# A change to a kernel

A Trainium2 kernel in Tile for eight cores. Each change is traced through the code before it is run; then its result is given, and at the end why.

## The inputs

From the reference program:

~~~python
kernel_name = 'mk_decoder_preln_d1_seqx_r4_f9f6ab'
~~~

The reference program's inputs, by name, type and shape, before any split over the cores:

~~~text
x: bfloat16 [8, 256, 256]
ctx_1024: bfloat16 [8, 256, 256]
L0_attn_Wq: bfloat16 [256, 256]
L0_attn_bq: bfloat16 [256]
L0_attn_Wk: bfloat16 [256, 256]
L0_attn_bk: bfloat16 [256]
L0_attn_Wv: bfloat16 [256, 256]
L0_attn_bv: bfloat16 [256]
L0_attn_Wo: bfloat16 [256, 256]
L0_attn_bo: bfloat16 [256]
L0_xattn_Wq: bfloat16 [256, 256]
L0_xattn_Wk: bfloat16 [256, 256]
L0_xattn_Wv: bfloat16 [256, 256]
L0_xattn_Wfc: bfloat16 [256, 256]
L0_ffn_gamma: bfloat16 [256]
L0_ffn_beta: bfloat16 [256]
L0_ffn_Wg: bfloat16 [8, 256]
L0_ffn_W1: bfloat16 [8, 256, 1024]
L0_ffn_b1: bfloat16 [8, 1024]
L0_ffn_W2: bfloat16 [8, 1024, 256]
L0_ffn_b2: bfloat16 [8, 256]
~~~

## The kernel

This version passes the check below.

~~~python
import numpy as np
import ml_dtypes
from concourse import bass, mybir
from concourse.libnrt import TRN2_NUM_CORES_PER_NODE as NODE
from concourse.libnrt import PhysicalAddress, get_dma_mask_from_physical, logical_to_physical_core_id
from concourse.kernels.custom_comms.operand import DstId, remote_transfer
F32 = mybir.dt.float32
BF = mybir.dt.bfloat16
I32 = mybir.dt.int32
U32 = mybir.dt.uint32
AF = mybir.ActivationFunctionType
OP = mybir.AluOpType
AX = mybir.AxisListType
ET = mybir.EngineType
P = 128
EPS = 1e-5
W = 256
def input_shard_spec():
    ax = ("core_a", "core_b", "hbm")
    return {"x": (ax, None, None), "ctx_1024": (ax, None, None)}
def kernel(tc, ins, outs):
    nc = tc.nc
    with (
        tc.sbuf_pool(name="sb", bufs=1) as sb,
        tc.sbuf_pool(name="rot", bufs=4) as rot,
        tc.psum_pool(name="ps", bufs=6) as ps,
    ):
        body(tc, nc, ins, outs[0], sb, rot, ps)
def body(tc, nc, ins, out, sb, rot, ps):
    V, S, G, T, SY = nc.vector, nc.scalar, nc.gpsimd, nc.tensor, nc.sync
    g = lambda n: ins["L0_" + n]
    cb_ = np.zeros((P, 392), np.float32)
    cb_[:, 0:128] = np.eye(128)
    cb_[:, 128:256] = np.kron(np.eye(8), np.ones((16, 16)))
    cb_[:, 256:264] = np.kron(np.eye(8), np.ones((16, 1)))
    cb_[:, 264:392] = np.triu(np.ones((128, 128)), 1)
    cdram = nc.inline_tensor(cb_.astype(ml_dtypes.bfloat16), name="consts_bf")
    def bank(dt=F32, shape=None):
        return ps.tile(shape or [P, 512], dt, name="bank", tag="bank")
    def ld(eng, name, shape, src, dt=BF):
        t = sb.tile(shape, dt, name=name)
        eng.dma_start(out=t[:], in_=src)
        return t
    nat = lambda ap: ap.rearrange("(t p) d -> p t d", p=P)
    row = lambda ap: ap.rearrange("(o d) -> o d", o=1)
    S.preload_act_table_set("natural_log_exp_and_others")
    pid = nc.partition_id()
    with tc.manual_schedule():
        def ldT(name, src):
            t = sb.tile([P, 2, 256], BF, name=name)
            SY.dma_start_transpose(out=t[:], in_=src)
            return t
        xs = ld(SY, "xs", [P, 2, 256], nat(ins["x"][0, :, :]))
        cst = ld(S, "cst", [P, 392], cdram[:, :])
        ident, ltri = cst[:, 0:128], cst[:, 264:392]
        wk_n = ld(SY, "wk_n", [P, 2, 256], nat(g("attn_Wk")[:, :]))
        wv_n = ld(SY, "wv_n", [P, 2, 256], nat(g("attn_Wv")[:, :]))
        wq_n = ld(SY, "wq_n", [P, 2, 256], nat(g("attn_Wq")[:, :]))
        cx = ld(SY, "cx", [P, 2, 256], nat(ins["ctx_1024"][0, :, :]))
        wkv = sb.tile([P, 2, 2, 256], BF, name="wkv")
        SY.dma_start(out=wkv[:, :, 0, :], in_=nat(g("xattn_Wk")[:, :]))
        SY.dma_start(out=wkv[:, :, 1, :], in_=nat(g("xattn_Wv")[:, :]))
        wo_n = ld(SY, "wo_n", [P, 2, 256], nat(g("attn_Wo")[:, :]))
        woT = ldT("woT", g("attn_Wo")[:, :])
        qm = sb.tile([P, 2, 256], BF, name="qm")
        SY.dma_start(out=qm[:], in_=nat(g("xattn_Wq")[:, :]))
        wfc = sb.tile([P, 2, 272], BF, name="wfc")
        SY.dma_start(out=wfc[:, :, 0:256], in_=nat(g("xattn_Wfc")[:, :]))
        ones = sb.tile([P, 512], BF, name="ones")
        V.memset(ones[:], 1.0)
        brow = sb.tile([P, 4, 256], BF, name="brow")
        V.memset(brow[:], 0.0)
        vin = sb.tile([P, 256], BF, name="vin")
        V.memset(vin[:], 0.0)
        b2n = sb.tile([P, 256], BF, name="b2n")
        V.memset(b2n[:], 0.0)
        b1t = sb.tile([P, 8, P], BF, name="b1t")
        V.memset(b1t[:], 0.0)
        def brow_ld(i, n):
            G.dma_start(out=brow[0:1, i, :], in_=row(g(n)[:]))
        brow_ld(0, "attn_bk")
        brow_ld(2, "attn_bv")
        brow_ld(1, "attn_bq")
        w1 = [sb.tile([P, 2, 1024], BF, name=f"w1_{e}") for e in range(8)]
        w2 = [sb.tile([P, 8, 256], BF, name=f"w2_{e}") for e in range(8)]
        def w2_ld(e, fs):
            SY.dma_start(out=w2[e][:, fs, :], in_=g("ffn_W2")[e, :, :].rearrange("(k p) d -> p k d", p=P)[:, fs, :])
        for e in range(8):
            SY.dma_start(out=w1[e][:], in_=g("ffn_W1")[e, :, :].rearrange("(k p) f -> p k f", p=P))
            if e > 0:
                w2_ld(e - 1, slice(0, 8))
        w2_ld(7, slice(0, 4))
        w2_ld(7, slice(4, 8))
        onef = sb.tile([P, P], F32, name="onef")
        V.memset(onef[:], 1.0)
        ye = [sb.tile([P, 2, W], BF, name=f"ye{i}") for i in range(2)]
        yT = sb.tile([P, 2, 512 + W], BF, name="yT")
        hh = [sb.tile([P, 8, W], BF, name=f"hh{i}") for i in range(2)]
        every = sb.tile([P, 8, 512], BF, name="every")
        fsel = sb.tile([P, 8, W], BF, name="fsel")
        def warm(n):
            pw = bank()
            for _ in range(n):
                T.matmul(pw[:], ones[:, 0:P], ones[:], start=True, stop=True)
        def T2(name, w=256, dt=BF):
            return sb.tile([P, 2, w], dt, name=name)
        mhalf = sb.tile([P, 2], F32, name="mhalf")
        G.memset(mhalf[:], -0.5)
        def cb(name, val):
            t = sb.tile([P, 1], F32, name=name)
            V.memset(t[:], float(val))
            return t[:]
        LN16 = float(0.5 * np.log(65536.0))
        c_eps, c_eps10, c_den = cb("c_eps", EPS), cb("c_eps10", 1e-10 / 1.00001), cb("c_den", 1e-6)
        def rsq(dst, src, bias, tag):
            l = rot.tile(list(src.shape), F32, name="l", tag="rsq" + tag)
            S.activation(l[:], src, AF.Ln, bias=bias)
            S.activation(dst, l[:], AF.Exp, scale=-0.5)
        def transp(src):
            pt = bank(BF, [P, 2, 256])
            for t in range(2):
                for k in range(2):
                    T.transpose(pt[:, k, t * P:(t + 1) * P], src[:, t, k * P:(k + 1) * P], ident)
            return pt
        warm(6)
        mv = sb.tile([P, 2, 2], F32, name="mv")
        rstd = sb.tile([P, 2], F32, name="rstd")
        h, xc = T2("h"), T2("xc")
        hT = sb.tile([P, 2, 2, P], BF, name="hT")
        wkT = T2("wkT")
        sts = []
        for t in range(2):
            st = rot.tile([P, 6], F32, name="st")
            V.bn_stats(st[:], xs[:, t, :])
            sts.append(st)
        for t in range(2):
            V.bn_aggr(mv[:, t, :], sts[t][:])
        rsq(rstd[:], mv[:, :, 1], c_eps, "a")
        brow_ld(3, "attn_bo")
        G.dma_start(out=vin[0:8, :], in_=g("ffn_Wg")[:, :])
        G.dma_start(out=vin[8:9, :], in_=row(g("ffn_gamma")[:]))
        G.dma_start(out=vin[9:10, :], in_=row(g("ffn_beta")[:]))
        G.dma_start(out=b2n[0:8, :], in_=g("ffn_b2")[:, :])
        G.dma_start(out=b1t[0:8, :, :], in_=g("ffn_b1")[:, :].rearrange("e (k f) -> k e f", f=P))
        for t in range(2):
            V.tensor_scalar(xc[:, t, :], xs[:, t, :], mv[:, t, 0:1], None, OP.subtract)
        wqT, wvT, cT = T2("wqT"), T2("wvT"), T2("cT")
        pt = transp(wk_n)
        S.copy(wkT[:], pt[:])
        ptv = transp(wv_n)
        for t in range(2):
            V.tensor_scalar(h[:, t, :], xc[:, t, :], rstd[:, t:t + 1], None, OP.mult)
        for t in range(2):
            ph_ = bank(BF, [P, 2, P])
            for k in range(2):
                T.transpose(ph_[:, k, :], h[:, t, k * P:(k + 1) * P], ident)
            (V.tensor_copy if t == 0 else S.copy)(hT[:, t, :, :], ph_[:])
        S.copy(wvT[:], ptv[:])
        pt = transp(wq_n)
        V.tensor_copy(wqT[:], pt[:])
        small = ps.tile([P, 256], F32, name="small", tag="small", bufs=1)
        iota = sb.tile([P, W], BF, name="iota")
        G.iota(iota[:], pattern=[[1, W]], base=1, channel_multiplier=0, allow_small_or_imprecise_dtypes=True)
        o1 = ones[:, 0:P]
        kr, ke, vs, qr, qe = T2("kr"), T2("ke"), T2("vs"), T2("qr"), T2("qe")
        m_ = sb.tile([P, 256], F32, name="phi_m")
        r_ = sb.tile([P, 256], F32, name="phi_r")
        rq = T2("phi_q", dt=F32)
        pk = []
        for t in range(2):
            pk.append(bank())
            for k in range(2):
                T.matmul(pk[t][:, 0:256], hT[:, t, k, :], wkT[:, k, :], start=(k == 0), stop=False)
            T.matmul(pk[t][:, 0:256], o1, brow[:, 0, :], start=False, stop=True)
        ptc = transp(cx)
        pv = [bank(F32, [P, 256]) for _ in range(2)]
        for t in range(2):
            for k in range(2):
                T.matmul(pv[t][:], hT[:, t, k, :], wvT[:, k, :], start=(k == 0), stop=False)
            T.matmul(pv[t][:], o1, brow[:, 2, :], start=False, stop=True)
        for k in range(2):
            for c in range(2):
                T.matmul(small[:, k:k + 1], wo_n[:, c, k * P:(k + 1) * P], ones[:, 0:1], start=(c == 0), stop=(c == 1))
        pq = [bank(F32, [P, 256]) for _ in range(2)]
        for m in range(2):
            for k in range(2):
                T.matmul(pq[m][:], wqT[:, k, m * P:(m + 1) * P], hT[:, :, k, :], start=(k == 0), stop=False)
            T.matmul(pq[m][:], brow[:, 1, m * P:(m + 1) * P], ones[:, 0:256], start=False, stop=True)
        wom = sb.tile([P, 2], F32, name="wom")
        boc, bocc = sb.tile([P, 2], F32, name="boc"), sb.tile([P, 2], F32, name="bocc")
        cols = sb.tile([P, 2, 10], F32, name="cols")
        V.tensor_scalar(m_[:], pk[0][:, 0:256], 0.0, None, OP.min)
        S.activation(r_[:], pk[1][:, 0:256], AF.Relu, scale=-1.0)
        V.tensor_scalar(kr[:, 0, :], pk[0][:, 0:256], 0.0, None, OP.max)
        S.activation(ke[:, 0, :], m_[:], AF.Exp)
        S.activation(ke[:, 1, :], r_[:], AF.Exp, scale=-1.0)
        V.tensor_scalar(kr[:, 1, :], pk[1][:, 0:256], 0.0, None, OP.max)
        V.tensor_copy(vs[:, 0, :], pv[0][:])
        S.copy(vs[:, 1, :], pv[1][:])
        V.tensor_copy(cT[:], ptc[:])
        for m in range(2):
            S.activation(rq[:, m, :], pq[m][:], AF.Relu, scale=-1.0)
        for m in range(2):
            S.activation(qe[:, m, :], rq[:, m, :], AF.Exp, scale=-1.0)
        V.tensor_scalar(wom[:], small[:, 0:2], 1.0 / 256, None, OP.mult)
        V.tensor_scalar(qr[:, 0, :], pq[0][:], 0.0, None, OP.max)
        S.activation(qr[:, 1, :], pq[1][:], AF.Relu)
        bob = sb.tile([P, 2], BF, name="bob")
        wocT = T2("wocT")
        G.tensor_scalar(wocT[:, 0, :], woT[:, 0, :], wom[:, 0:1], None, OP.subtract)
        kvm, kz = T2("kvm", P), T2("kz", P)
        pz = ps.tile([P, 2, P], F32, name="pz", tag="acc", bufs=1)
        kparts = [(x, t) for t in range(2) for x in (kr, ke)]
        for m in range(2):
            for i, (x, t) in enumerate(kparts):
                T.matmul(small[:, 44 + m:45 + m], x[:, t, m * P:(m + 1) * P], ones[:, 0:1], start=(i == 0), stop=(i == 3))
        zs = sb.tile([P, 2], F32, name="zs")
        V.tensor_copy(zs[:], small[:, 44:46])
        mask = cst[:, 128:256]
        for m in range(2):
            V.tensor_scalar(kz[:, m, :], mask, zs[:, m:m + 1], None, OP.mult)
        for m in range(2):
            mm = slice(m * P, (m + 1) * P)
            for i, (x, t) in enumerate(kparts):
                T.matmul(pz[:, m, :], x[:, t, mm], vs[:, t, mm], start=(i == 0), stop=(i == 3))
        for k in range(2):
            T.matmul(small[:, 16 + k * 10:26 + k * 10], vin[:, k * P:(k + 1) * P], ident[:, 0:10], start=True, stop=True)
            T.matmul(small[:, 36 + k:37 + k], brow[:, 3, k * P:(k + 1) * P], ident[:, 0:1], start=True, stop=True)
        V.tensor_copy(cols[:], small[:, 16:36].rearrange("p (k e) -> p k e", k=2))
        V.tensor_copy(boc[:], small[:, 36:38])
        V.tensor_copy(bob[:], boc[:])
        wfT = T2("wfT")
        ptf = transp(wfc)
        S.copy(wfT[:], ptf[:])
        pd = bank(F32, [P, 2, 256])
        for m in range(2):
            for x in (qe, qr):
                T.matmul(pd[:, m, :], kz[:, m, :], x[:, m, :], start=(x is qe), stop=(x is qr))
        den, rd = T2("den", dt=F32), T2("rd", dt=F32)
        for m in range(2):
            S.activation(den[:, m, :], pd[:, m, :], AF.Ln, bias=c_den)
        for m in range(2):
            S.activation(rd[:, m, :], den[:, m, :], AF.Exp, scale=-1.0)
        for m in range(2):
            V.tensor_tensor(kvm[:, m, :], pz[:, m, :], mask, OP.mult)
        gam = sb.tile([P, 2], F32, name="gam")
        gb = sb.tile([P, 2, 17], F32, name="gb")
        G.memset(gb[:, :, 8:9], -1.0 / 4096)
        G.tensor_scalar(gam[:], cols[:, :, 8], float(1.00001 ** -0.5), None, OP.mult)
        bet = cols[:, :, 9]
        for k in range(2):
            G.tensor_scalar(gb[:, k, 0:8], cols[:, k, 0:8], gam[:, k:k + 1], None, OP.mult)
            G.tensor_scalar(gb[:, k, 9:17], cols[:, k, 0:8], cols[:, k, 9:10], None, OP.mult)
        pc = [bank(), None]
        def ctx_kv(t):
            for k in range(2):
                T.matmul(pc[t][:], cT[:, k, t * P:(t + 1) * P], wkv[:, k, :, :].rearrange("p a b -> p (a b)"), start=(k == 0), stop=(k == 1))
        ctx_kv(0)
        pn = bank(F32, [P, 2, 256])
        for m in range(2):
            for x in (qe, qr):
                T.matmul(pn[:, m, :], kvm[:, m, :], x[:, m, :], start=(x is qe), stop=(x is qr))
        for k in range(2):
            T.matmul(small[:, 40:41], o1, bob[:, k:k + 1], start=(k == 0), stop=(k == 1))
        pc[1] = bank()
        ctx_kv(1)
        nk = sb.tile([P, 2], F32, name="nk")
        nkm = sb.tile([P, 2], F32, name="nkm")
        rk = sb.tile([P, 2], BF, name="rk")
        vvs = [rot.tile([P, 256], F32, name="vv") for _ in range(2)]
        V.tensor_copy(vvs[0][:], pc[0][:, 256:512])
        for t in range(2):
            junk = rot.tile([P, 256], F32, name="junk")
            S.activation(junk[:], pc[t][:, 0:256], AF.Square, accum_out=nk[:, t:t + 1])
        S.copy(vvs[1][:], pc[1][:, 256:512])
        oT, prod = T2("oT"), T2("prod")
        gT = sb.tile([P, 2, 2, 17], BF, name="gT")
        V.tensor_scalar(wocT[:, 1, :], woT[:, 1, :], wom[:, 1:2], None, OP.subtract)
        V.scalar_tensor_tensor(bocc[:], small[:, 40:41].to_broadcast([P, 2]), -1.0 / 256, boc[:], OP.mult, OP.add)
        for m in range(2):
            V.tensor_tensor(oT[:, m, :], pn[:, m, :], rd[:, m, :], OP.mult)
        V.tensor_copy(gT[:, 0, :, :], gb[:])
        V.tensor_tensor(gT[:, 1, :, :], gb[:], gT[:, 0, :, :], OP.subtract)
        xT, xsq = T2("x1cT"), T2("xsq")
        pxs = []
        for c in range(2):
            px = bank()
            for t in range(2):
                T.matmul(px[:, t * P:(t + 1) * P], xc[:, t, c * P:(c + 1) * P], ident, start=(t == 0), stop=False, skip_group_check=True)
            pxs.append(px)
        pa = [ps.tile([P, 256], F32, name="pa", tag="acc", bufs=1), None]
        def y1_part(t):
            T.matmul(pa[t][:], ident, xs[:, t, :], start=True, stop=False, skip_group_check=True)
            T.matmul(pa[t][:], ident, cx[:, t, :], start=False, stop=False, skip_group_check=True)
            T.matmul(pa[t][:], o1, brow[:, 3, :], start=False, stop=False, skip_group_check=True)
        def y1_attn(t):
            for m in range(2):
                T.matmul(pa[t][:], oT[:, m, t * P:(t + 1) * P], woT[:, m, :], start=False, stop=(m == 1), skip_group_check=True)
        for m in range(2):
            for c in range(2):
                T.matmul(pxs[c][:, 0:256], wocT[:, m, c * P:(c + 1) * P], oT[:, m, :], start=False, stop=(m == 1), skip_group_check=True)
        y1_part(0)
        gsb = sb.tile([P, 8], F32, name="gsb")
        cbias = sb.tile([P, 8], F32, name="cbias")
        for j in range(2):
            for k in range(2):
                T.matmul(small[:, 48:65], o1, gT[:, j, k, :], start=(j + k == 0), stop=(j + k == 2))
        for m in range(2):
            for j in range(2):
                for k in range(2):
                    T.matmul(small[:, 66 + m * 9:75 + m * 9], wfT[:, k, m * P:(m + 1) * P], gT[:, j, k, 0:9], start=(j + k == 0), stop=(j + k == 2))
        for k in range(2):
            T.matmul(small[:, 208 + k * 8:216 + k * 8], b2n[:, k * P:(k + 1) * P], ident[:, 0:8], start=True, stop=True)
        for y in ye:
            G.memset(y[:], 0.0)
        G.tensor_scalar(nkm[:], nk[:], 1e-24, None, OP.max)
        G.tensor_tensor(rk[:], nkm[:], mhalf[:], OP.pow)
        V.tensor_scalar(xT[:, 0, :], pxs[0][:, 0:256], bocc[:, 0:1], None, OP.add)
        S.activation(xT[:, 1, :], pxs[1][:, 0:256], AF.Identity, bias=bocc[:, 1:2])
        V.tensor_tensor(prod[:, 0, :], pc[0][:, 0:256], vvs[0][:], OP.mult)
        V.tensor_tensor(prod[:, 1, :], pc[1][:, 0:256], vvs[1][:], OP.mult)
        V.tensor_tensor(xsq[:, 0, :], xT[:, 0, :], xT[:, 0, :], OP.mult)
        S.activation(xsq[:, 1, :], xT[:, 1, :], AF.Square)
        x2 = T2("x2", dt=F32)
        y1 = T2("y1", dt=F32)
        z = T2("z")
        mv2 = sb.tile([P, 2, 2], F32, name="mv2")
        nq = sb.tile([P, 2], F32, name="nq")
        rn = sb.tile([P, 2], F32, name="rn")
        s2 = sb.tile([P, 2], F32, name="s2")
        s3 = sb.tile([P, 2], F32, name="s3")
        lg = T2("lg", 8, F32)
        r0 = T2("r0", 9, F32)
        poq = [bank() for _ in range(2)]
        qsq, qk = T2("qsq"), T2("qk")
        for m in range(2):
            for c in range(2):
                T.matmul(poq[m][:, 0:256], qm[:, c, m * P:(m + 1) * P], xT[:, c, :], start=(c == 0), stop=(c == 1))
        for m in range(2):
            S.activation(qsq[:, m, :], poq[m][:, 0:256], AF.Square)
        for m in range(2):
            for t in range(2):
                T.matmul(pxs[0][:, 260 + m:261 + m], prod[:, t, m * P:(m + 1) * P], rk[:, t:t + 1], start=(t == 0), stop=(t == 1))
        V.tensor_copy(wfc[:, :, 256:265], small[:, 66:84].rearrange("p (m e) -> p m e", m=2))
        V.tensor_scalar(gsb[:], small[:, 48:56], 16.0, None, OP.mult)
        kvc = sb.tile([P, 2], F32, name="kvc")
        V.tensor_copy(kvc[:], pxs[0][:, 260:262])
        for u in range(2):
            for c in range(2):
                T.matmul(pxs[1][:, 256 + u:257 + u], xsq[:, c, u * P:(u + 1) * P], ones[:, 0:1], start=(c == 0), stop=(c == 1))
        ve1 = sb.tile([P, 2], F32, name="ve1")
        V.tensor_copy(cbias[:], small[:, 57:65])
        V.tensor_scalar(ve1[:], pxs[1][:, 256:258], 1.0 / 256, EPS, OP.mult, OP.add)
        V.tensor_scalar(qk[:, 0, :], poq[0][:, 0:256], kvc[:, 0:1], None, OP.mult)
        S.activation(qk[:, 1, :], poq[1][:, 0:256], AF.Copy, scale=kvc[:, 1:2])
        y1_attn(0)
        for u in range(2):
            for m in range(2):
                T.matmul(pxs[0][:, 256 + u:257 + u], qsq[:, m, u * P:(u + 1) * P], ones[:, 0:1], start=(m == 0), stop=(m == 1))
        V.scalar_tensor_tensor(nq[:], ve1[:], 1e-24, pxs[0][:, 256:258], OP.mult, OP.max)
        G.tensor_tensor(rn[:], nq[:], mhalf[:], OP.pow)
        sy0 = sb.tile([P, 1], F32, name="sy0")
        S.activation(y1[:, 0, :], pa[0][:], AF.Identity, accum_out=sy0[:])
        pom = bank(F32, [P, 2, 256])
        pa[1] = bank(F32, [P, 256])
        y1_part(1)
        for t in range(2):
            for m in range(2):
                T.matmul(pom[:, t, :], qk[:, m, t * P:(t + 1) * P], wfc[:, m, 0:256], start=(m == 0), stop=(m == 1))
        prm = poq[1][:, 256:274].rearrange("p (t e) -> p t e", t=2)
        for t in range(2):
            tt = slice(t * P, (t + 1) * P)
            for m in range(2):
                T.matmul(prm[:, t, :], qk[:, m, tt], wfc[:, m, 256:265], start=(m == 0), stop=(m == 1))
        y1_attn(1)
        S.copy(y1[:, 1, :], pa[1][:])
        G.tensor_copy(fsel[:], ident[:, 0:8].unsqueeze(2).to_broadcast([P, 8, W]))
        pr = small[:, 112:130].rearrange("p (t e) -> p t e", t=2)
        for t in range(2):
            tt = slice(t * P, (t + 1) * P)
            for j in range(2):
                for k in range(2):
                    T.matmul(pr[:, t, :], cT[:, k, tt], gT[:, j, k, 0:9], start=(j + k == 0), stop=False)
            for j in range(2):
                for k in range(2):
                    T.matmul(pr[:, t, :], xT[:, k, tt], gT[:, j, k, 0:9], start=False, stop=(j + k == 2))
        warm(9)
        st = rot.tile([P, 6], F32, name="st")
        nm = sb.tile([P, 2], F32, name="nm")
        V.tensor_scalar(nm[:, 1:2], sy0[:], -1.0 / 4096, None, OP.mult)
        V.scalar_tensor_tensor(x2[:, 0, :], pom[:, 0, :], rn[:, 0:1], y1[:, 0, :], OP.mult, OP.add)
        V.scalar_tensor_tensor(nm[:, 0:1], prm[:, 0, 8:9], rn[:, 0:1], nm[:, 1:2], OP.mult, OP.add)
        V.scalar_tensor_tensor(x2[:, 1, :], pom[:, 1, :], rn[:, 1:2], y1[:, 1, :], OP.mult, OP.add)
        junk = rot.tile([P, 256], F32, name="junk")
        S.activation(junk[:], x2[:, 0, :], AF.Square, scale=1.0 / 16, bias=nm[:, 0:1], accum_out=mv2[:, 0, 1:2])
        V.tensor_copy(r0[:], pr)
        V.bn_stats(st[:], x2[:, 1, :])
        V.scalar_tensor_tensor(r0[:, 0, :], prm[:, 0, :], rn[:, 0:1], r0[:, 0, :], OP.mult, OP.add)
        V.bn_aggr(mv2[:, 1, :], st[:])
        rsq(s2[:], mv2[:, :, 1], c_eps10, "b")
        V.scalar_tensor_tensor(r0[:, 1, :], prm[:, 1, :], rn[:, 1:2], r0[:, 1, :], OP.mult, OP.add)
        for t in range(2):
            V.scalar_tensor_tensor(r0[:, t, 0:8], gsb[:], r0[:, t, 8:9], r0[:, t, 0:8], OP.mult, OP.add)
        mx = T2("mx", 8, F32)
        ix = T2("ix", 8, U32)
        io8 = sb.tile([P, 8], F32, name="io8")
        V.tensor_scalar(io8[:], iota[:, 0:8], -1.0, None, OP.add)
        for t in range(2):
            V.scalar_tensor_tensor(lg[:, t, :], r0[:, t, 0:8], s2[:, t:t + 1], cbias[:], OP.mult, OP.add)
        nmn, nms = sb.tile([P, 2], F32, name="nmn"), sb.tile([P, 2], F32, name="nms")
        G.tensor_scalar(nmn[:, 0:1], nm[:, 0:1], 16.0, None, OP.mult)
        G.tensor_scalar(nmn[:, 1:2], mv2[:, 1, 0:1], -1.0, None, OP.mult)
        G.tensor_tensor(nms[:], nmn[:], s2[:], OP.mult)
        S.activation(z[:, 0, :], x2[:, 0, :], AF.Identity, scale=s2[:, 0:1], bias=nms[:, 0:1])
        S.preload_act_table_set("gelu_apprx_tanh_and_others")
        G.tensor_scalar(z[:, 1, :], x2[:, 1, :], s2[:, 1:2], nms[:, 1:2], OP.mult, OP.add)
        a3 = sb.tile([P, 2], F32, name="a3")
        c3 = sb.tile([P, 2], F32, name="c3")
        G.tensor_scalar(a3[:], mv2[:, :, 1], EPS, None, OP.add)
        G.tensor_tensor(s3[:], a3[:], mhalf[:], OP.pow)
        G.tensor_scalar(a3[:], s3[:], 1.0, None, OP.add)
        G.tensor_tensor(c3[:], s3[:], nmn[:], OP.mult)
        for t in range(2):
            V.max(mx[:, t, :], lg[:, t, :])
        for t in range(2):
            V.max_index(ix[:, t, :], mx[:, t, :], lg[:, t, :])
        io8b = io8[:].unsqueeze(1).unsqueeze(1).to_broadcast([P, 2, 2, 8])
        oh = sb.tile([P, 2, 2, 8], BF, name="oh")
        V.tensor_tensor(oh[:], io8b, ix[:, :, 0:2].rearrange("p t j -> p j t").unsqueeze(3).to_broadcast([P, 2, 2, 8]), OP.is_equal)
        cs = T2("cs", 24)
        sel = cs[:, :, 16:24]
        V.tensor_tensor(sel, oh[:, 0, :, :], oh[:, 1, :, :], OP.add)
        pp = small[:, 160:208]
        pcnt = bank()
        for j in range(2):
            for t in range(2):
                T.matmul(pcnt[:, 0:8], ones[:, 0:P], oh[:, j, t, :], start=(j + t == 0), stop=(j + t == 2))
        for j in range(2):
            T.matmul(pp[:, 0:16], ltri, oh[:, j, :, :].rearrange("p t e -> p (t e)"), start=(j == 0), stop=False)
        for j in range(2):
            T.matmul(pp[:, 8:16], ones[:, 0:P], oh[:, j, 0, :], start=False, stop=(j == 1))
        pos = T2("pos", 8, F32)
        ci = sb.tile([1, 8], I32, name="ci")
        ci2 = sb.tile([1, 8], I32, name="ci2")
        V.tensor_scalar(ci[0:1, 0:8], pcnt[0:1, 0:8], 1.0, None, OP.max)
        V.scalar_tensor_tensor(pos[:], pp[:, 0:16].rearrange("p (t e) -> p t e", t=2), 1.0, sel, OP.add, OP.mult)
        warm(3)
        WHY = "sums of 0/1 selections of this core's 256 tokens"
        engs = {"pe": (T, ET.PE), "act": (S, ET.Activation), "dve": (V, ET.DVE)}
        r1, r2 = {}, {}
        def load_counts(key):
            eng, et = engs[key]
            k1, kw, k2 = eng.to_reg(1), eng.to_reg(W), eng.to_reg(2)
            _, cnt = nc.values_load_multi_w_load_instructions(ci[0:1, :], engines=[et], min_val=1, max_val=256, skip_runtime_bounds_check_because=WHY)
            for e in range(8):
                r1[key, e], r2[key, e] = eng.shape_register(e), eng.shape_register(8 + e)
            u = [(k1, k1)] * 3
            def move(*es):
                eng.move_shape(
                    [r[key, e] for e in es for r in (r1, r2)],
                    [s for e in es for s in ([(k1, cnt[e])] + u, [(k1, cnt[e]), (kw, k2)] + u[:2])],
                )
            def rest():
                for e in (1, 3, 5):
                    move(e, e + 1)
                move(7)
            move(0)
            return rest
        def d1(ap, key, e):
            return ap.shape_from_register(r1[key, e])
        def d2(ap, key, e):
            return ap.shape_from_register(r2[key, e])
        acc = [None, None]
        def onehot(e, eng):
            pm_ = rot.tile([P, 2, W], BF, name="pm", bufs=8)
            for t in range(2):
                eng.tensor_scalar(pm_[:, t, :], iota[:], pos[:, t, e:e + 1], None, OP.is_equal)
            return pm_
        def gather_mm(e, pm_):
            px = [bank(F32, [P, W]) for _ in range(2)]
            for k in range(2):
                for t in range(2):
                    T.matmul(d1(px[k][:], "pe", e), z[:, t, k * P:(k + 1) * P], d1(pm_[:, t, :], "pe", e), start=(t == 0), stop=(t == 1))
            return px
        def gather_ev(e, px):
            xg = rot.tile([P, 2, W], BF, name="xg", bufs=2)
            V.tensor_scalar(d1(xg[:, 0, :], "dve", e), d1(px[0][:], "dve", e), gam[:, 0:1], bet[:, 0:1], OP.mult, OP.add)
            S.activation(d1(xg[:, 1, :], "act", e), d1(px[1][:], "act", e), AF.Identity, scale=gam[:, 1:2], bias=bet[:, 1:2])
            return xg
        def l1(e, xg, b):
            ph = bank(F32, [P, 2, W])
            T.matmul(d2(ph[:], "pe", e), b1t[:, e, :], d2(fsel[:, 2 * b:2 * b + 2, :], "pe", e), start=True, stop=False, skip_group_check=True)
            for j in range(2):
                f = 2 * b + j
                for k in range(2):
                    T.matmul(d1(ph[:, j, :], "pe", e), w1[e][:, k, f * P:(f + 1) * P], d1(xg[:, k, :], "pe", e), start=False, stop=(k == 1), skip_group_check=True)
            S.activation(d2(hh[e % 2][:, 2 * b:2 * b + 2, :], "act", e), d2(ph[:], "act", e), AF.Gelu_apprx_tanh)
        def l2(e, py, d):
            for f in range(8):
                T.matmul(d1(py[d], "pe", e), w2[e][:, f, d * P:(d + 1) * P], d1(hh[e % 2][:, f, :], "pe", e), start=(f == 0), stop=(f == 7))
        def y_ev(e, py, d):
            if (e, d) == (6, 1):
                V.tensor_scalar(d1(ye[0][:, 1, :], "dve", 6), d1(py[1], "dve", 6), b2c[:, 1, 6:7], None, OP.add)
            else:
                S.activation(d1(ye[e % 2][:, d, :], "act", e), d1(py[d], "act", e), AF.Identity, bias=b2c[:, d, e:e + 1])
        def place(e):
            V.tensor_copy(yT[:, :, bass.ds(off[e], W)], ye[e % 2][:])
        ys = sb.tile([P, 4, 256], BF, name="ys")
        GT = sb.tile([P, 4, 2, P], BF, name="GT")
        ex = T2("ex", 8, F32)
        ssum = sb.tile([P, 2], F32, name="ssum")
        dn = sb.tile([P, 2], F32, name="dn")
        gt = sb.tile([P, 2, 2], F32, name="gt")
        posc = sb.tile([P, 2, 2, 2], F32, name="posc")
        pw = [T2(f"pw{i}", W) for i in range(2)]
        res0, res1 = sb.tile([P, 256], F32, name="res0"), sb.tile([P, 256], BF, name="res1")
        b2c = T2("b2c", 8, F32)
        def prefix():
            for t in range(2):
                V.tensor_tensor_scan(cs[:, t, 0:7], ones[:, 0:7], cs[:, t, 15:22], 0.0, OP.mult, OP.add)
        th = T2("th", 8, F32)
        def softmax_a():
            V.tensor_tensor(th[:], mx[:], mx[:, :, 0:1].to_broadcast([P, 2, 8]), OP.subtract)
        def softmax_b():
            V.tensor_scalar(ex[:], th[:], -1.0, 1.0, OP.mult, OP.add)
            V.reciprocal(ex[:], ex[:])
            V.scalar_tensor_tensor(ex[:], th[:], 1.0, ex[:], OP.add, OP.mult)
            V.tensor_reduce(ssum[:], ex[:], AX.X, OP.add)
        def gates_a():
            offs = sb.tile([P, 8], F32, name="offs")
            pq2 = T2("pq2", 8, F32)
            pr2 = sb.tile([P, 2, 2, 8], F32, name="pr2")
            V.scalar_tensor_tensor(dn[:], ssum[:], 1e-9, ex[:, :, 1], OP.mult, OP.add)
            V.tensor_copy(offs[:], pp[:, 24:32])
            V.tensor_scalar(dn[:], dn[:], 1.0, None, OP.add)
            V.tensor_tensor(pq2[:], pos[:], offs[:].unsqueeze(1).to_broadcast([P, 2, 8]), OP.add)
            V.reciprocal(gt[:, 0, :], dn[:])
            for j in range(2):
                V.tensor_tensor(pr2[:, j, :, :], pq2[:], oh[:, j, :, :], OP.mult)
            V.tensor_tensor(gt[:, 1, :], gt[:, 0, :], ex[:, :, 1], OP.mult)
            V.tensor_reduce(posc[:, 0, :, :], pr2[:], AX.X, OP.add)
            V.tensor_scalar(posc[:, 1, :, :], posc[:, 0, :, :], -256.0, None, OP.add)
        def scat(i, t):
            if True:
                tmp = rot.tile([P, 2, W], BF, name="ptmp", bufs=4)
                for j in range(2):
                    V.tensor_scalar(tmp[:, j, :], iota[:], posc[:, i, j, t:t + 1], gt[:, j, t:t + 1], OP.is_equal, OP.mult)
                G.tensor_tensor(pw[i][:, t, :], tmp[:, 0, :], tmp[:, 1, :], OP.add)
        def scat_t(i):
            pt = bank(BF, [P, 2, 2, P])
            for j in range(2):
                for t in range(2):
                    T.transpose(pt[:, j, t, :], pw[i][:, t, j * P:(j + 1) * P], ident)
            S.copy(GT[:, 2 * i:2 * i + 2, :, :], pt[:])
        def accum(t, j, src, start=False, stop=False):
            T.matmul(acc[t][:], GT[:, j, t, :], src, start=start, stop=stop, skip_group_check=True)
        V.memset(cs[:, :, 7:8], 0.0)
        V.tensor_copy(cs[:, :, 15:16], cs[:, :, 23:24])
        pm = [None] * 8
        pm[0] = onehot(0, V)
        rest = load_counts("pe")
        px = gather_mm(0, pm[0])
        warm(1)
        rest()
        rest = load_counts("dve")
        rest_a = load_counts("act")
        xg = gather_ev(0, px)
        rest()
        rest_a()
        pm[1] = onehot(1, V)
        pm[2] = onehot(2, V)
        for e in range(4, 8):
            pm[e] = onehot(e, G)
        G.memset(every[:, 0, 0:16], 0.0)
        for e in range(8):
            l1(e, xg, 0)
            l1(e, xg, 1)
            if e < 7:
                px = gather_mm(e + 1, pm[e + 1])
                xgn = gather_ev(e + 1, px)
            if e == 0:
                V.tensor_copy(b2c[:], small[:, 208:224].rearrange("p (k e) -> p k e", k=2))
                prefix()
                softmax_a()
            if e == 1:
                S.activation(th[:], th[:], AF.Tanh, scale=0.5)
                pm[3] = onehot(3, V)
            if e == 2:
                softmax_b()
            if e == 3:
                gates_a()
            if e in (4, 5):
                for t in range(2):
                    scat(e - 4, t)
            if e == 5:
                for t in range(2):
                    G.tensor_scalar((res0, res1)[t][:], x2[:, t, :], a3[:, t:t + 1], c3[:, t:t + 1], OP.mult, OP.add)
            if e == 6:
                scat_t(0)
            if e > 0:
                if e < 7:
                    py2 = bank(F32, [P, 2, W])
                    py = [py2[:, d, :] for d in range(2)]
                else:
                    py = [bank(F32, [P, W])[:] for _ in range(2)]
                l2(e - 1, py, 0)
            if e < 7:
                l1(e, xg, 2)
            if e == 1:
                for t in range(2):
                    T.matmul(pp[:, 24:32], ones[:, 0:P], cs[:, t, 0:8], start=(t == 0), stop=(t == 1))
                V.tensor_copy(ci2[0:1, :], pp[0:1, 24:32])
                _, off = nc.values_load_multi_w_load_instructions(ci2[0:1, :], engines=[ET.DVE], min_val=0, max_val=512, skip_runtime_bounds_check_because=WHY)
            if e > 0:
                l2(e - 1, py, 1)
                for d in range(2):
                    y_ev(e - 1, py, d)
                place(e - 1)
            if e == 7:
                l1(e, xg, 2)
            l1(e, xg, 3)
            if e == 6:
                scat_t(1)
            xg = xgn
        for t in range(2):
            acc[t] = ps.tile([P, 256], F32, name="acc", tag=("acc", "small")[t], bufs=1)
        fin = T2("fin")
        def back(pt, j, d):
            T.transpose(pt[:, d * P:(d + 1) * P], yT[:, d, j * P:(j + 1) * P], ident)
        pb = bank(BF, [P, 2, 256])
        py7 = [bank(F32, [P, W]) for _ in range(2)]
        for fs in (range(4), range(4, 8)):
            for d in range(2):
                for f in fs:
                    T.matmul(d1(py7[d][:], "pe", 7), w2[7][:, f, d * P:(d + 1) * P], d1(hh[1][:, f, :], "pe", 7), start=(f == 0), stop=(f == 7))
        for j in range(2):
            for d in range(2):
                back(pb[:, j, :], 2 + j, d)
        T.matmul(acc[1][:], ident, res1[:], start=True, stop=False, skip_group_check=True)
        S.activation(d1(yT[:, 0, 0:W], "act", 7), d1(py7[0][:], "act", 7), AF.Identity, bias=b2c[:, 0, 7:8])
        V.tensor_scalar(d1(yT[:, 1, 0:W], "dve", 7), d1(py7[1][:], "dve", 7), b2c[:, 1, 7:8], None, OP.add)
        pbs = [bank(BF, [P, 256]) for _ in range(2)]
        for d in range(2):
            for j in range(2):
                back(pbs[j], j, d)
        S.copy(ys[:, 2, :], pb[:, 0, :])
        V.tensor_copy(ys[:, 3, :], pb[:, 1, :])
        for t in range(2):
            for j in (2, 3):
                accum(t, j, ys[:, j, :], start=(t == 0 and j == 2))
        S.copy(ys[:, 0, :], pbs[0][:])
        V.tensor_copy(ys[:, 1, :], pbs[1][:])
        for t in range(2):
            for j in range(2):
                accum(t, j, ys[:, j, :], stop=(j == 1))
            if t == 0:
                V.tensor_tensor(fin[:, 0, :], acc[0][:], res0[:], OP.add)
            else:
                S.copy(fin[:, 1, :], acc[1][:])
    with tc.collective(replica_groups=[list(range(8))], shared_outs=[every[:]], sems=7) as cc:
        send_to_rank0(tc, cc, every, fin)
    store = lambda eng, b, src: eng.dma_start(out=out[b, :, :].rearrange("(t p) d -> p t d", p=P), in_=src)
    with tc.If(pid == 0):
        store(SY, 0, fin[:])
        for b in (1, 2, 3, 7, 4, 5, 6):
            store(SY if b in (1, 3, 4, 6) else S, b, every[:, b, :].rearrange("p (t d) -> p t d", t=2))
def send_to_rank0(tc, cc, every, fin):
    phys = lambda lg, slot: logical_to_physical_core_id(lg, slot, trn_type="TRN2")
    alike = all(phys(k, 0) == phys(k, 1) for k in range(NODE))
    for arm in tc.SwitchCoreId([ET.Pool], n=NODE if alike else 4 * NODE):
        slot = 0 if alike else arm.node_id_4 & 1
        lg = arm.logical % NODE
        rank = lg % 8
        first = lg - rank
        mask = lambda r: get_dma_mask_from_physical(phys(first + r, slot), phys(first, slot))
        if rank == 0:
            cc.wait_entry_barrier(synchronizes=[every[:]])
            for r in range(1, 8):
                cc.wait_inc(cc.sems[r - 1], bin(mask(r)).count("1"), acquire=[every[:, r, :]])
        else:
            to = PhysicalAddress.from_phys(phys(first, slot))
            cc.remote_dma_fused([
                remote_transfer(
                    dst_ids=[DstId(rid=to.rid, pnc=to.pnc)],
                    dma_engine_mask=mask(rank),
                    remote_sem=cc.sems[rank - 1].sem,
                    src=fin[:].rearrange("p t d -> p (t d)"),
                    dst=every[:, rank, :],
                )
            ])
~~~

## The check

Each version is built for the chip and then run in the instruction-level simulator with its race detector on. The run must end, and the outputs must be finite and agree with the reference within bounds. A version can fail by a data race, a semaphore race, a deadlock, NaN or inf, wrong values, a read of memory that it has not written, or a refusal by the build. The simulator fills memory that was never written with NaN and refuses most reads of bytes that still belong to an earlier tile. Tile gives a tile its slot at its first write; tiles of one tag take their slots in the order in which the code first writes them, while other ready work may be reordered; a deadlock over slots is found when the kernel is built.

## Change 1, to the kernel above

~~~diff
--- before.py
+++ after.py
@@ -499,8 +499,8 @@
             for f in range(8):
                 T.matmul(d1(py[d], "pe", e), w2[e][:, f, d * P:(d + 1) * P], d1(hh[e % 2][:, f, :], "pe", e), start=(f == 0), stop=(f == 7))
         def y_ev(e, py, d):
-            if (e, d) == (6, 1):
-                V.tensor_scalar(d1(ye[0][:, 1, :], "dve", 6), d1(py[1], "dve", 6), b2c[:, 1, 6:7], None, OP.add)
+            if (e, d) == (6, 0):
+                V.tensor_scalar(d1(ye[0][:, 0, :], "dve", 6), d1(py[0], "dve", 6), b2c[:, 0, 6:7], None, OP.add)
             else:
                 S.activation(d1(ye[e % 2][:, d, :], "act", e), d1(py[d], "act", e), AF.Identity, bias=b2c[:, d, e:e + 1])
         def place(e):
@@ -551,7 +551,7 @@
             for j in range(2):
                 for t in range(2):
                     T.transpose(pt[:, j, t, :], pw[i][:, t, j * P:(j + 1) * P], ident)
-            S.copy(GT[:, 2 * i:2 * i + 2, :, :], pt[:])
+            (S.copy if i == 0 else V.tensor_copy)(GT[:, 2 * i:2 * i + 2, :, :], pt[:])
         def accum(t, j, src, start=False, stop=False):
             T.matmul(acc[t][:], GT[:, j, t, :], src, start=start, stop=stop, skip_group_check=True)
         V.memset(cs[:, :, 7:8], 0.0)
@@ -575,6 +575,9 @@
         for e in range(8):
             l1(e, xg, 0)
             l1(e, xg, 1)
+            if e == 7:
+                l1(e, xg, 2)
+                l1(e, xg, 3)
             if e < 7:
                 px = gather_mm(e + 1, pm[e + 1])
                 xgn = gather_ev(e + 1, px)
@@ -616,9 +619,8 @@
                 for d in range(2):
                     y_ev(e - 1, py, d)
                 place(e - 1)
-            if e == 7:
-                l1(e, xg, 2)
-            l1(e, xg, 3)
+            if e < 7:
+                l1(e, xg, 3)
             if e == 6:
                 scat_t(1)
             xg = xgn
@@ -627,15 +629,15 @@
         fin = T2("fin")
         def back(pt, j, d):
             T.transpose(pt[:, d * P:(d + 1) * P], yT[:, d, j * P:(j + 1) * P], ident)
-        pb = bank(BF, [P, 2, 256])
+        pb = [bank(BF, [P, 256]) for _ in range(2)]
         py7 = [bank(F32, [P, W]) for _ in range(2)]
         for fs in (range(4), range(4, 8)):
             for d in range(2):
                 for f in fs:
                     T.matmul(d1(py7[d][:], "pe", 7), w2[7][:, f, d * P:(d + 1) * P], d1(hh[1][:, f, :], "pe", 7), start=(f == 0), stop=(f == 7))
-        for j in range(2):
-            for d in range(2):
-                back(pb[:, j, :], 2 + j, d)
+        for d in range(2):
+            for j in range(2):
+                back(pb[j], 2 + j, d)
         T.matmul(acc[1][:], ident, res1[:], start=True, stop=False, skip_group_check=True)
         S.activation(d1(yT[:, 0, 0:W], "act", 7), d1(py7[0][:], "act", 7), AF.Identity, bias=b2c[:, 0, 7:8])
         V.tensor_scalar(d1(yT[:, 1, 0:W], "dve", 7), d1(py7[1][:], "dve", 7), b2c[:, 1, 7:8], None, OP.add)
@@ -643,16 +645,16 @@
         for d in range(2):
             for j in range(2):
                 back(pbs[j], j, d)
-        S.copy(ys[:, 2, :], pb[:, 0, :])
-        V.tensor_copy(ys[:, 3, :], pb[:, 1, :])
-        for t in range(2):
-            for j in (2, 3):
-                accum(t, j, ys[:, j, :], start=(t == 0 and j == 2))
+        S.copy(ys[:, 2, :], pb[0][:])
+        V.tensor_copy(ys[:, 3, :], pb[1][:])
+        for t in range(2):
+            for j in (3, 2):
+                accum(t, j, ys[:, j, :], start=(t == 0 and j == 3))
         S.copy(ys[:, 0, :], pbs[0][:])
         V.tensor_copy(ys[:, 1, :], pbs[1][:])
         for t in range(2):
-            for j in range(2):
-                accum(t, j, ys[:, j, :], stop=(j == 1))
+            for j in (1, 0):
+                accum(t, j, ys[:, j, :], stop=(j == 0))
             if t == 0:
                 V.tensor_tensor(fin[:, 0, :], acc[0][:], res0[:], OP.add)
             else:
~~~

### Trace

1. Hunks in order.
 - `y_ev`: for expert 6 the half on VectorE becomes d=0, and d=1 falls to ScalarE. It touches `ye[0]`, `py[0]`, `py[1]` and `b2c`.
 - `scat_t`: the i=1 evacuation into `GT[:, 2:4]` moves from ScalarE to VectorE.
 - Main loop, e=7: `l1(7, xg, 2)` and `l1(7, xg, 3)` move to right after b=0,1, ahead of `l2(6, ...)`. It touches two "bank" tiles and `hh[1]`.
 - Loop tail: `l1(e, xg, 3)` now runs under `if e < 7`.
 - `pb`: one [P,2,256] tile becomes two [P,256] tiles of tag "bank", and the transposes run d outer, j inner.
 - `ys` copies read `pb[0][:]` and `pb[1][:]`; the accumulation order becomes 3,2 and then 1,0, with start at j=3 and stop at j=0.

2. `y_ev`, operands. The new line is `V.tensor_scalar(d1(ye[0][:, 0, :], "dve", 6), d1(py[0], "dve", 6), b2c[:, 0, 6:7], None, OP.add)`. Is `py[0]` an access pattern here? At e=7, `py = [bank(F32, [P, W])[:] for _ in range(2)]`, so it is, of shape [P,256], like the output. Is register `r1["dve", 6]` set? `load_counts("dve")` creates all eight; `move(0)` sets 0, and `rest()` moves (1,2), (3,4), (5,6), then 7. It is set before the loop. ScalarE needs `r1["act", 6]`, set by `rest_a()`. The bias column `b2c[:, 1, 6:7]` is written at e=0 by `V.tensor_copy(b2c[:], ...)`.

3. `y_ev`, banks. VectorE may now read `py[0]` while TensorE writes `py[1]`. At e=7 these are two tiles, and each PSUM tile is padded to a bank, so no bank × quadrant is shared. For e<7 both halves sit in `py2`, but there both evacuations stay on ScalarE. That closes the collision question.

4. `y_ev`, `ye[0]`. VectorE writes row 0 and ScalarE row 1; `place(6)` on VectorE reads both. The latest earlier users are `place(4)` and ScalarE's `y_ev(4, ...)`. These are plain tile accesses, so Tile places the semaphores: ScalarE's row 1 waits for `place(4)`, and `place(6)` waits for ScalarE. Columns past the count keep finite earlier values, since `G.memset(y[:], 0.0)` filled both tiles.

5. `scat_t(1)`. `V.tensor_copy(GT[:, 2:4, :, :], pt[:])` has shape [P,2,2,128] on both sides, bf16. The Trainium skill's PSUM page lets VectorE read any dtype from PSUM at element alignment; the 4-byte demand is on writes, and this write goes to SBUF. Could it stall the VectorE queue for ever? It waits for four transposes of `pw[1]`, made by GpSimd at e=5 from `tmp` tiles that VectorE wrote at e=5. Everything it waits on precedes it, including `l1(6, xg, 3)` ahead of it on TensorE. No cycle arises.

6. Moved `l1` at e=7. Each call count: e=0 runs b=0,1, then b=2 by `if e < 7`, then b=3 by the new guard; e=3 the same; e=7 runs 0,1,2,3 early and neither later line. So each block runs once. Does `xg` hold expert 7? At the end of e=6, `xg = xgn`, gathered with `pm[7]`; no gather occurs at e=7, and the trailing `xg = xgn` there feeds nothing.

7. Is `hh[1]` overwritten too early? The Gelu of e=7 writes `hh[1][:, 4:8]`. Its previous reader is `l2(5, ...)`, issued at e=6 through `hh[e % 2]` with e=5. That is complete in program order before e=7, and Tile orders the write after the read. `l2(6, ...)` reads `hh[0]`, filled for b=3 at the end of e=6. The final matmuls read `hh[1]` after all four Gelus.

8. Slots of tag "bank", six. First writes from e=6 onward: ph(6,0), ph(6,1), px, px, pt0, py2, ph(6,2), ph(6,3), pt1; then at e=7 ph0, ph1, ph2, ph3, py0, py1; then py7 pair, pb[0], pb[1], pbs[0], pbs[1]. By ph3 of e=7 the six earlier writes are ph(6,2), ph(6,3), pt1, ph0, ph1, ph2; ph(6,2) frees when its Gelu ends, already ahead of it on ScalarE. py0 and py1 follow ph(6,3) and pt1, the latter released by the new VectorE copy, issued at e=6 before any e=7 VectorE work. No deadlock there.

9. The tail's demand. Is six enough with the extra `pb` tile? py7 pair plus `pb` pair is four; `pbs` makes six. The four older slots are freed by the Gelus and `y_ev(6, ...)`, all before their successors in code. `pb` is created ahead of `py7` but first written after it, and the slot is given at the first write; counted by either order at most six tiles are live. Banks in all: six, plus "small" and "acc", is eight, unchanged.

10. `back(pb[j], 2 + j, d)` with d outer. Trips: pb[0] cols 0:128 from yT[:,0,256:384]; pb[1] cols 0:128 from yT[:,0,384:512]; then both cols 128:256 with d=1. All 256 columns of each are written before the copies. Pairs of bf16 are aligned, unit step, even length, and these bf16 transposes never accumulate, so the cleared bits harm nothing here. Splitting also means the ScalarE read of `pb[0]` and the VectorE read of `pb[1]` fall in different banks.

11. Does expert 7's evacuation touch what `pb` reads? It writes `yT[:, d, 0:W]`, columns 0 to 255, and `pb` reads 256 to 511. `place(6)` precedes both in code.

12. Accumulation. For t=0: j=3 has `start=(t == 0 and j == 3)` true and is the first write of acc[0]; j=2, then 1, then 0 with stop. For t=1 the group opened with `T.matmul(acc[1][:], ident, res1[:], start=True, ...)`, so no start is needed. The two accs lie in different banks, so neither start clears the other's bits. GT index and `ys` index are the same j, so the sum has the same terms in another order, a rounding-level change. acc[0] is read by VectorE after j=0, while acc[1] is another bank.

13. Weighing. No fault remains. The riskiest new access is the early `l1(7, xg, 2)`/`l1(7, xg, 3)` writing `hh[1]` before `l2(6, ...)`; `d1(hh[e % 2][:, f, :], "pe", e)` with e=6 reads `hh[0]` and closes it. The slot order of the two `pb` tiles closes by the count of six. The forecast is that this version passes.

Verdict before the run: it passes the check (chance of passing: 92 in 100).

### Result

The version passed the check.

## Why change 1 passed

A near version read memory that it had not written, or went out of bounds:

~~~text
concourse.bass_interp.WorkerFailure: Worker process crashed during simulation: 1 (exit code 1), 2 (exit code 1), 3 (exit code 1), 4 (exit code 1), 5 (exit code 1), 6 (exit code 1), 7 (exit code 1), 8 (exit code 1)
Worker 1 raised RuntimeError: Attempt to read data for psum tensor bank_1228 (id: 88) accessed memory that's potentially conflicting with
- bank_470 (line 39, id: 24)
- bank_922 (line 39, id: 53)
~~~

From that version to this one:

~~~diff
--- before.py
+++ after.py
@@ -500,6 +500,6 @@
                 T.matmul(d1(py[d], "pe", e), w2[e][:, f, d * P:(d + 1) * P], d1(hh[e % 2][:, f, :], "pe", e), start=(f == 0), stop=(f == 7))
         def y_ev(e, py, d):
-            if e == 6:
-                V.tensor_scalar(yT[:, d, bass.ds(off[6], W)], py[d], b2c[:, d, 6:7], None, OP.add)
+            if (e, d) == (6, 0):
+                V.tensor_scalar(d1(ye[0][:, 0, :], "dve", 6), d1(py[0], "dve", 6), b2c[:, 0, 6:7], None, OP.add)
             else:
                 S.activation(d1(ye[e % 2][:, d, :], "act", e), d1(py[d], "act", e), AF.Identity, bias=b2c[:, d, e:e + 1])
@@ -619,6 +619,5 @@
                 for d in range(2):
                     y_ev(e - 1, py, d)
-                if e < 7:
-                    place(e - 1)
+                place(e - 1)
             if e < 7:
                 l1(e, xg, 3)
~~~

The version holds because each reader of a PSUM tile in the changed lines covers only what TensorE wrote there. In `l2`, the matmul output is `d1(py[d], "pe", e)`: it fills as many columns as expert e has tokens on this core (at least one), not all W = 256. The new evacuation reads `d1(py[0], "dve", 6)`, with a register that `load_counts("dve")` loads from the same `ci` row. The write to `ye[0]` has the same extent. `place` may then copy all 256 columns, because `G.memset(y[:], 0.0)` filled both `ye` tiles before the loop.

The near version lacked this limit: `V.tensor_scalar(yT[:, d, bass.ds(off[6], W)], py[d], ...)` read all 256 columns of a tile whose tail was never written. The message says that a read of `bank_1228` touched memory potentially conflicting with `bank_470` and `bank_922`, older tiles of the tag. It names no instruction, but the only PSUM read among the lines that differ is that of `py[d]`, so `bank_1228` is one of expert 6's two `py` tiles.

The rule comes from the message and the stated check: the simulator refuses most reads of bytes that still belong to an earlier tile.

On a chip. No chip run of this version is shown, and a pass in the simulator leaves that open.

The trace in hindsight. Step 2 decided it in substance: it quoted the `d1` forms and showed that `r1["dve", 6]` is loaded before use. Step 4 added that the memset keeps the columns past the count finite. Neither set the columns `l2` writes against the columns VectorE reads, which is the point the near version fails on, and step 13 ranked the early `l1` on `hh[1]` as the riskiest access instead. Step 9 miscounts the older slots: six are reused, four freed by expert 7's Gelus and two by `y_ev(6, ...)`, not four in all; its conclusion stands. The pass settles, at the build, the slot order of steps 8 and 9.

To carry over. When an evacuation of a PSUM tile filled to a runtime count is moved or retargeted, compare the columns the matmul writes with the columns the new read covers; a full-width read needs a full-width write in that tile.
